# Adaptive-norm multi-head attention with a residual, followed by a GRU layer

A Trainium2 kernel in raw Bass, and a series of changes to it. Each change is traced through the code, then its result is given.

The kernel handles 128 sequences of 32 steps as 32 groups of four sequences, and each engine runs its own `body` through `pipeline`: 12 unrolled bodies, a loop over bodies 12 to 31, and an unrolled tail. The `LAG_` constants say how many bodies behind the input each stage runs, so one body touches several groups at once. The tensor engine writes eight PSUM banks, the scalar and vector engines read them, mostly into two- or four-slot SBUF buffers, gpsimd does part of the normalisation and splitting, and the sync queue loads inputs and spreads keys into `k_diag`. After the attention pipeline, `gru_steps` walks the 32 time steps over the same banks, and the sync queue stores the result in pairs of steps. All ordering between engines comes from explicit semaphores, many of which count one increment per group or step.

## The inputs

The reference program's inputs, by name, type and shape:

~~~text
x: float32 [128, 32, 256]
cond_2048: float32 [128, 256]
L0_cond_W_emb: float32 [256, 512]
L0_cond_b_emb: float32 [512]
L0_cond_g_norm: float32 [256]
L0_cond_W_qkv: float32 [256, 768]
L0_cond_g_q: float32 [16]
L0_cond_g_k: float32 [16]
L0_cond_W_out: float32 [256, 256]
L1_cond_W_ih: float32 [256, 768]
L1_cond_W_hh: float32 [256, 768]
L1_cond_b_ih: float32 [768]
L1_cond_b_hh: float32 [768]
~~~

## The kernel

This version passes the check below. Parts that the changes do not touch are left out, as marked.

~~~python
from contextlib import ExitStack
import concourse.bass as bass
from concourse import mybir
F32 = mybir.dt.float32
F32R = mybir.dt.float32r
ALU = mybir.AluOpType
ACT = mybir.ActivationFunctionType
AX_X = mybir.AxisListType.X
P = 128
B, T, D = 128, 32, 256
HEADS, DH = 16, 16
KC = D // P
GB = P // T
NG = B // GB
HC = HEADS // KC
BANK = 512
VW = DH + 1
RMS_EPS = 1e-6
LAG_X = 0
LAG_MOD = 1
LAG_QK = 2
LAG_V = LAG_QKT = 3
LAG_S = 5
LAG_PV = 6
LAG_OUT = 7
LAG_X2T = 8
UNROLL = 4
FIRST_LOOPED = 12
def adaptive_attention_gru(
    nc: bass.Bass, x, cond, w_emb, b_emb, g_norm, w_qkv, g_q, g_k, w_out, w_ih, w_hh, b_ih, b_hh, out,
):
    ctx = ExitStack()
    with ctx:
        def sb(name, shape, dt=F32):
            return ctx.enter_context(nc.sbuf_tensor(name, shape, dt))
        def bank(name):
            return ctx.enter_context(nc.psum_tensor(name, [P, BANK], F32))
        def sem(name):
            return ctx.enter_context(nc.semaphore(name))
# ... lines 40 to 71 left out
        NS = 2 * HEADS + 1
# ... lines 73 to 85 left out
        v_diag = sb("v_diag", [P, 4, GB, HEADS, VW])
        row_max = sb("row_max", [P, 2, HEADS])
        logits = sb("logits", [P, 2, HEADS * T])
        probs = sb("probs", [P, 2, HEADS * T])
        probsT = sb("probsT", [P, 2, HEADS, T])
        inv_sum = sb("inv_sum", [P, 2, HEADS])
        o_sb = sb("o_sb", [P, 2, D])
        oT = sb("oT", [P, 2, D])
        oT_hi = sb("oT_hi", [P, 2, D], F32R)
        oT_lo = sb("oT_lo", [P, 2, D], F32R)
        x2 = sb("x2", [P, 2, D])
        x2T = sb("x2T", [P, KC * T * B])
        pair_hi = sb("pair_hi", [P, 2, KC, 2 * B], F32R)
        pair_lo = sb("pair_lo", [P, 2, KC, 2 * B], F32R)
        freed = k_diag[:, :, :, :, :].rearrange("p s j h k -> p (s j h k)")
        taken = [0]
        def gru_tile(*shape):
            n = 1
            for size in shape:
                n *= size
            flat = freed[:, taken[0]:taken[0] + n]
            taken[0] += n
            names = " ".join("abc"[:len(shape)])
            sizes = {k: v for k, v in zip("abc", shape)}
            return flat.rearrange(f"p ({names}) -> p {names}", **sizes)
        r_g, z_g, omz, rh, npre, n_g, zh, zn = (gru_tile(KC, B) for _ in range(8))
        yT = gru_tile(2, KC, B)
        y_out = gru_tile(2, 2, D)
        banks = [bank(f"bank{i}") for i in range(8)]
        p_xT, p_vx2, p_qkT, p_s, p_o, p_w = banks[0:6]
        p_qk = banks[6:8]
        p_x2T, p_v = p_vx2[:, 0:D], p_vx2[:, D:2 * D]
        x_loaded = [sem(f"x_loaded{i}") for i in range(8)]
        cond_loaded = sem("cond_loaded")
        emb_loaded = sem("emb_loaded")
        vec_loaded = sem("vec_loaded")
        qkv_loaded = sem("qkv_loaded")
        wo_loaded = sem("wo_loaded")
        ih_loaded = sem("ih_loaded")
        hh_loaded = sem("hh_loaded")
        ident_zero = sem("ident_zero")
        ident_ready = sem("ident_ready")
        condT_ps = sem("condT_ps")
        condT_ready = sem("condT_ready")
        emb_ps = sem("emb_ps")
        vec_ps = sem("vec_ps")
        vec_cols_ready = sem("vec_cols_ready")
        vec_ready = sem("vec_ready")
        mod_ready = sem("mod_ready")
        diag_clear = sem("diag_clear")
        ones_ready = sem("ones_ready")
# ... lines 137 to 198 left out
        out_done = [sem("out_done0"), sem("out_done1")]
        def group(base, u, lag, count=NG):
            g = base + (u - lag)
            if isinstance(g, int) and not 0 <= g < count:
                return None
            return g
        def later(g, n):
            return not isinstance(g, int) or g >= n
        def spread(g, slot):
            return (g - slot) * (8 * HC) + 16 * HC
        def pipeline(eng, body, last):
            for i in range(FIRST_LOOPED):
                body(i - i % UNROLL, i % UNROLL)
            with eng.Fori(FIRST_LOOPED // UNROLL, NG // UNROLL) as q:
                for u in range(UNROLL):
                    body(q * UNROLL, u)
            for i in range(NG, last + 1):
                body(i - i % UNROLL, i % UNROLL)
        def norm_columns(n):
            if isinstance(n, int):
                return (0 if n >= LAG_QK else NS - 1), (NS if n < NG else NS - 1)
            return 0, NS
        def gru_bank(pair_slot, chunk, part):
            return banks[4 * pair_slot + 2 * chunk + part]
        def pair_index(base, n):
            return (base // 4) * 2 + n if isinstance(base, int) else turn[0] * 2 + n
        def has_pair(base, n):
            return not isinstance(base, int) or base // 2 + n < T // 2
        def x2T_pair(u):
            return x2T[:, :].rearrange("p (c u n) -> p c u n", c=KC, n=2 * B)[:, :, u, :]
        turn = [0]
        def gru_steps(eng, body):
            for s in range(4):
                body(0, s)
            with eng.Fori(1, T // 4 - 1) as q:
                turn[0] = q
                for s in range(4):
                    body(q * 4, s)
            for s in range(4):
                body(T - 4, s)
        R_COL, Z_COL, IN_COL, HN_COL, SPARE_COL = 0, 2 * B, 0, 2 * B, 3 * B
        block = ctx.enter_context(nc.Block())
        @block.sync
        def _(sp):
            x_groups = x.rearrange("(g b) t d -> (b t) g d", b=GB)
            def load_x(i):
                n = NG // len(x_loaded)
                sp.dma_start(x_in[:, n * i:n * i + n, :], x_groups[:, n * i:n * i + n, :]).then_inc(x_loaded[i], 16)
            sp.dma_start(cond_sb[:, :], cond).then_inc(cond_loaded, 16)
            load_x(0)
            sp.dma_start(stage_w[:, :, :], w_qkv.rearrange("(c p) n -> p c n", p=P)).then_inc(qkv_loaded, 16)
            load_x(1)
            sp.dma_start(stage_wo[:, :, :], w_out.rearrange("(c p) n -> p c n", p=P)).then_inc(wo_loaded, 16)
            load_x(2)
            sp.dma_start(w_hh_sb[:, :, :], w_hh.rearrange("(c p) n -> p c n", p=P)).then_inc(hh_loaded, 16)
            for i in range(3, len(x_loaded)):
                load_x(i)
            sp.wait_ge(wqkv_ready, 1)
            sp.dma_start(stage_w[:, :, :], w_ih.rearrange("(c p) n -> p c n", p=P)).then_inc(ih_loaded, 16)
            sp.wait_ge(ones_ready, 1)
            def body(base, u):
                g = group(base, u, LAG_QKT)
                if g is not None:
                    slot = (u - LAG_QKT) % 2
                    sp.wait_ge(kT_ready, g + 1)
                    for hd in range(HC):
                        rows = slice(DH * hd, DH * hd + DH)
                        sp.dma_start(k_diag[rows, slot, :, hd, :],
                                     kT[rows, slot, :].rearrange("p (j k) -> p j k", k=T)).then_inc(k_diag_ready[slot], 16)
            pipeline(sp, body, NG - 1 + LAG_QKT)
            with sp.Fori(0, T // 4) as q:
                for slot in range(2):
                    sp.wait_ge(y_ready, q * 4 + 2 * slot + 2)
                    sp.wait_ge(x2T_ready, NG)
                    sp.dma_start(out[:, :, :].rearrange("b (u e) d -> b u (e d)", e=2)[:, q * 2 + slot, :],
                                 y_out[:, slot, :, :].rearrange("p e d -> p (e d)")).then_inc(out_done[slot], 16)
            for slot in range(2):
                sp.wait_ge(out_done[slot], 16 * (T // 4))
        @block.gpsimd
        def _(pool):
            pool.memset(ident[:, :], 0.0).then_inc(ident_zero, 1)
            pool.wait_ge(ident_zero, 1)
            pool.affine_select(out=ident[:, :], in_=ident[:, :], compare_op=ALU.not_equal, fill=1.0, base=0,
                               pattern=[[-1, P]], channel_multiplier=1).then_inc(ident_ready, 1)
            LATE_WEIGHTS = NG
            def split_late_weights():
                pool.wait_ge(ih_loaded, 16)
                pool.tensor_copy(wih_hi[:, :, :], stage_w[:, :, :]).then_inc(wih_hi_ready, 1)
                pool.wait_ge(wih_hi_ready, 1)
                pool.tensor_tensor(wih_lo[:, :, :], stage_w[:, :, :], wih_hi[:, :, :].bitcast(F32),
                                   ALU.subtract).then_inc(wih_ready, 1)
            def body(base, u):
                g = group(base, u, LAG_MOD)
                if g is not None:
                    slot = (u - LAG_MOD) % 2
                    shift = mod_shift[:, :, g, :].unsqueeze(3).broadcast_to([P, KC, GB, T])
                    pool.wait_ge(xmod_ready, g + 1)
                    if later(g, 2):
                        pool.wait_ge(xn_lo_ready, g - 1)
# ... lines 298 to 318 left out
                if n is not None:
# ... lines 320 to 324 left out
                    pool.wait_ge(newton_step, 3 * n + 1)
                    pool.tensor_tensor(b, a, ms4[:, nslot, lo:hi], ALU.mult).then_inc(newton_step, 1)
                    pool.wait_ge(newton_step, 3 * n + 2)
                    pool.tensor_tensor(a, threes[:, lo:hi], b, ALU.subtract).then_inc(newton_step, 1)
                    pool.wait_ge(newton_step, 3 * n + 3)
                    if later(n, 2):
                        pool.wait_ge(xhat_ready, min(n - 1, NG) if isinstance(n, int) else n - 1)
                        if later(n, 2 + LAG_QK):
                            pool.wait_ge(qkn_ready, n - 1 - LAG_QK)
                    pool.tensor_tensor(rs[:, nslot, lo:hi], a, y0, ALU.mult).then_inc(rs_ready, 1)
                if isinstance(base, int) and base + u == LATE_WEIGHTS:
                    split_late_weights()
            pool.memset(threes[:, :], 3.0).then_inc(threes_ready, 1)
            pool.wait_ge(threes_ready, 1)
            pool.wait_ge(mod_ready, 1)
            pipeline(pool, body, NG - 1 + LAG_OUT)
            pool.wait_ge(x2T_ready, NG)
            def split_pair(u, slot):
                pool.wait_ge(pair_hi_ready, u + 1)
                pool.tensor_tensor(pair_lo[:, slot, :, :], x2T_pair(u), pair_hi[:, slot, :, :].bitcast(F32),
                                   ALU.subtract).then_inc(pair_lo_ready, 1)
# ... lines 346 to 364 left out
        def _(act):
            act.dma_start(w_emb_sb[:, :, :], w_emb.rearrange("(c p) n -> p c n", p=P)).then_inc(emb_loaded, 16)
            for row, vector in ((0, b_ih), (6, b_hh), (12, b_emb), (16, g_norm)):
                n = vector.shape[0] // P
                act.dma_start(vec_rows[row:row + n, :], vector.rearrange("(n p) -> n p", p=P)).then_inc(vec_loaded, 16)
            for row, gain in ((18, g_q), (19, g_k)):
                act.dma_start(vec_rows[row:row + 1, :].rearrange("o (h d) -> o h d", d=DH),
                              gain.unsqueeze(0).unsqueeze(0).broadcast_to([1, HC, DH])).then_inc(vec_loaded, 16)
            act.preload_act_table_set("natural_log_exp_and_others")
            act.wait_ge(vec_ps, 1)
            act.copy(vec_cols[:, :], p_o[:, 0:20]).then_inc(vec_cols_ready, 1)
            act.wait_ge(condT_ps, 1)
            act.copy(h[:, 1, :, :], p_w[:, 0:KC * B].rearrange("p (c b) -> p c b", c=KC)).then_inc(condT_ready, 1)
            act.wait_ge(qkv_loaded, 16)
            act.copy(wqkv_hi[:, :, :], stage_w[:, :, :]).then_inc(wqkv_hi_ready, 1)
            def body(base, u):
                m = group(base, u, LAG_MOD)
# ... lines 382 to 387 left out
                if n is not None:
                    if isinstance(n, int):
                        if n % 4 == 0:
                            act.wait_ge(x_loaded[n // 4], 16)
                        if n == FIRST_LOOPED - 1:
                            for loaded in x_loaded[FIRST_LOOPED // 4:]:
                                act.wait_ge(loaded, 16)
                    if later(n, 2):
                        act.wait_ge(ms4_ready, n - 1)
                    if later(n, 1):
                        act.wait_ge(ssx_ready, n)
                g = group(base, u, LAG_PV)
                if g is not None:
                    slot = (u - LAG_PV) % 2
# ... lines 402 to 405 left out
                if m is not None:
                    mslot = (u - LAG_MOD) % 2
                    act.activation(xhat[:, mslot, :], x_in[:, m, :], ACT.Copy,
                                   scale=rs[:, mslot, NS - 1:NS]).then_inc(xhat_ready, 1)
                if n is not None:
                    act.activation(square_x[:, :], x_in[:, n, :], ACT.Square, scale=(DH / D) ** 0.5,
                                   accum_out=ss[:, nslot, NS - 1:NS]).then_inc(ssx_ready, 1)
                g = group(base, u, LAG_QK)
                if g is not None:
                    act.wait_ge(qk_ps, g + 1)
                    if later(g, 1):
                        act.wait_ge(ssqk_ready, g)
                    act.activation(square_qk[:, :], p_qk[(u - LAG_QK) % 2][:, :], ACT.Square).then_inc(sq_ready, 1)
                g = group(base, u, LAG_OUT)
                if g is not None:
                    slot = (u - LAG_OUT) % 2
                    act.wait_ge(oT_ready, g + 1)
                    if later(g, 2):
                        act.wait_ge(w_ps, g - 1)
                    act.copy(oT_hi[:, slot, :].rearrange("p (c b t) -> p b c t", c=KC, b=GB),
                             oT[:, slot, :].rearrange("p (b c t) -> p b c t", c=KC, b=GB))\
                       .then_inc(oT_hi_ready, 1)
                def values(sequences):
                    for b in sequences:
                        rows = slice(T * b, T * b + T)
                        last = act.copy(v_diag[rows, (u - LAG_V) % 4, b, :, 0:DH],
                                        p_v[rows, :].rearrange("p (h d) -> p h d", h=HEADS))
                    return last
                v = group(base, u, LAG_V)
                if v is not None:
                    act.wait_ge(v_ps, v + 1)
                    if later(v, 4):
                        act.wait_ge(o_ps, v - 3)
                    if isinstance(v, int) and v == 0:
                        act.wait_ge(ones_ready, 2)
                d = group(base, u, LAG_X2T)
                if d is not None:
                    act.wait_ge(x2T_ps, d + 1)
                if v is not None:
                    values(range(0, 2))
                if d is not None:
                    act.copy(x2T[:, :].rearrange("p (c t g b) -> p c t g b", c=KC, t=T, b=GB)[:, :, :, d, :],
                             p_x2T.rearrange("p (c b t) -> p c t b", c=KC, b=GB)).then_inc(x2T_ready, 1)
                if m is not None:
                    slot = (u - LAG_MOD) % 2
                    act.wait_ge(xn_ready, m + 1)
                    if later(m, 2):
                        act.wait_ge(v_ps, m - 1)
                    act.copy(xn_hi[:, slot, :], xn[:, slot, :]).then_inc(xn_hi_ready, 1)
                n = group(base, u, LAG_X, NG + LAG_QK)
                if n is not None:
                    lo, hi = norm_columns(n)
                    act.wait_ge(ms4_ready, n + 1)
                    act.activation(ln_ms[:, nslot, lo:hi], ms4[:, nslot, lo:hi], ACT.Ln).then_inc(ln_ready, 1)
                    act.wait_ge(ln_ready, n + 1)
                    if later(n, 2):
                        act.wait_ge(rs_ready, n - 1)
                    act.activation(rs0[:, nslot, lo:hi], ln_ms[:, nslot, lo:hi], ACT.Exp,
                                   scale=-0.5).then_inc(rs0_ready, 1)
                if v is not None:
                    values(range(2, GB)).then_inc(v_ready, 1)
                g = group(base, u, LAG_QKT)
                if g is not None:
                    slot = (u - LAG_QKT) % 2
                    act.wait_ge(qkT_ps, g + 1)
                    if later(g, 2):
                        act.wait_ge(k_diag_ready[slot], spread(g - 2, slot))
                    act.copy(kT[:, slot, :], p_qkT[:, D:2 * D]).then_inc(kT_ready, 1)
                    if later(g, 4):
                        act.wait_ge(s_ps, g - 3)
                    act.activation(qT[:, (u - LAG_QKT) % 4, :], p_qkT[:, 0:D], ACT.Copy,
                                   scale=gqk[:, 0:1]).then_inc(qT_ready, 1)
            act.wait_ge(vec_ready, 1)
            pipeline(act, body, NG - 1 + LAG_X2T)
            act.preload_act_table(ACT.Sigmoid)
            act.wait_ge(gru_bias_ready, 1)
            act.wait_ge(x2T_ready, NG)
            def split_pair(u, slot):
                act.copy(pair_hi[:, slot, :, :], x2T_pair(u)).then_inc(pair_hi_ready, 1)
            split_pair(0, 0)
            split_pair(1, 1)
# ... lines 487 to 506 left out
        def _(dve):
# ... lines 508 to 522 left out
            for c in range(KC):
                last = dve.tensor_scalar(mod_shift[:, c, :, :].rearrange("p g b -> p (g b)"),
                                         p_s[:, (KC + c) * B:(KC + c) * B + B], bemb[:, KC + c:KC + c + 1], None,
                                         ALU.add)
            last.then_inc(mod_ready, 1)
            dve.wait_ge(mod_ready, 1)
            dve.wait_ge(wqkv_hi_ready, 1)
            dve.tensor_tensor(wqkv_lo[:, :, :], stage_w[:, :, :], wqkv_hi[:, :, :].bitcast(F32),
                              ALU.subtract).then_inc(wqkv_ready, 1)
            def output_weights():
                dve.wait_ge(wo_loaded, 16)
                dve.wait_ge(ident_ready, 1)
                for c in range(KC):
                    last = dve.tensor_tensor(stage_wo[:, c, c * P:c * P + P], stage_wo[:, c, c * P:c * P + P],
                                             ident[:, :], ALU.add)
                last.then_inc(wo_sum, 1)
                dve.wait_ge(wo_sum, 1)
                dve.tensor_copy(wo_hi[:, :, :], stage_wo[:, :, :]).then_inc(wo_hi_ready, 1)
                dve.wait_ge(wo_hi_ready, 1)
                dve.tensor_tensor(wo_lo[:, :, :], stage_wo[:, :, :], wo_hi[:, :, :].bitcast(F32),
                                  ALU.subtract).then_inc(wo_ready, 1)
            def gru_biases():
                dve.tensor_tensor(bsum[:, :], bih[:, 0:2 * KC], bhh[:, 0:2 * KC], ALU.add).then_inc(gru_bias, 1)
                dve.wait_ge(gru_bias, 1)
                dve.tensor_scalar(bneg[:, :], bsum[:, :], -1.0, None, ALU.mult).then_inc(gru_bias_ready, 1)
            def body(base, u):
                o = group(base, u, LAG_OUT)
                if o is not None:
                    slot = (u - LAG_OUT) % 2
                    o_heads = p_o[:, 0:GB * HEADS // 4 * VW].rearrange("p (n f) -> p n f", f=VW)
                    dve.wait_ge(o_ps, o + 1)
                    dve.reciprocal(inv_sum[:, slot, :], o_heads[:, :, DH]).then_inc(inv_ready, 1)
                    dve.wait_ge(inv_ready, o + 1)
                    dve.tensor_tensor(o_sb[:, slot, :].rearrange("p (n d) -> p n d", d=DH), o_heads[:, :, 0:DH],
                                      inv_sum[:, slot, :].unsqueeze(2).broadcast_to([P, HEADS, DH]),
                                      ALU.mult).then_inc(o_ready, 1)
                g = group(base, u, LAG_PV)
                if g is not None:
                    slot = (u - LAG_PV) % 2
# ... lines 562 to 566 left out
                if o is not None:
                    slot = (u - LAG_OUT) % 2
                    dve.wait_ge(o_ready, o + 1)
                    if later(o, 2):
                        dve.wait_ge(oT_lo_ready, o - 1)
                    dve.transpose(oT[:, slot, :], o_sb[:, slot, :]).then_inc(oT_ready, 1)
                g = group(base, u, LAG_MOD)
                if g is not None:
                    slot = (u - LAG_MOD) % 2
                    dve.wait_ge(xT_ps, g + 1)
                    if later(g, 2):
                        dve.wait_ge(xn_ready, g - 1)
                    dve.tensor_tensor(xmod[:, slot, :].rearrange("p (c b t) -> p c b t", c=KC, b=GB),
                                      p_xT[:, 0:D].rearrange("p (c b t) -> p c b t", c=KC, b=GB),
                                      mod_scale[:, :, g, :].unsqueeze(3).broadcast_to([P, KC, GB, T]),
                                      ALU.mult).then_inc(xmod_ready, 1)
                g = group(base, u, LAG_QKT)
                if g is not None:
                    slot = (u - LAG_QKT) % 2
                    dve.wait_ge(rs_ready, g + LAG_QK + 1)
                    if later(g, 2):
                        dve.wait_ge(qkT_ps, g - 1)
                    dve.tensor_tensor(qkn[:, slot, :].rearrange("p (h d) -> p h d", d=DH),
                                      p_qk[slot][:, :].rearrange("p (h d) -> p h d", d=DH),
                                      rs[:, (u - 1) % 2, 0:2 * HEADS].unsqueeze(2).broadcast_to([P, 2 * HEADS, DH]),
                                      ALU.mult).then_inc(qkn_ready, 1)
                g = group(base, u, LAG_QK)
                nslot = u % 2
                if g is not None:
                    dve.wait_ge(sq_ready, g + 1)
                    dve.tensor_reduce(ss[:, nslot, 0:2 * HEADS],
                                      square_qk[:, :].rearrange("p (h d) -> p h d", d=DH),
                                      AX_X, ALU.add).then_inc(ssqk_ready, 1)
                n = group(base, u, LAG_X, NG + LAG_QK)
                if n is not None:
                    lo, hi = norm_columns(n)
                    if g is not None:
                        dve.wait_ge(ssqk_ready, g + 1)
                    if lo < NS - 1 < hi or g is None:
                        dve.wait_ge(ssx_ready, n + 1)
                    if later(n, 2):
# ... lines 608 to 616 left out
                if o is not None:
                    slot = (u - LAG_OUT) % 2
                    dve.wait_ge(w_ps, o + 1)
                    if later(o, 2):
                        dve.wait_ge(x2T_ps, o - 1)
                    dve.tensor_tensor(x2[:, slot, :], p_w[:, 0:D], x_in[:, o, :], ALU.add).then_inc(x2_ready, 1)
                if g is not None:
                    slot = (u - LAG_S) % 2
# ... lines 625 to 635 left out
            def store_step(t, s, pair_slot):
                dve.wait_ge(y_ps, t + 1)
                if s % 2 == 0 and later(t, 4):
                    dve.wait_ge(out_done[s // 2], (t - s) * 4)
                for c in range(KC):
                    last = dve.tensor_copy(y_out[:, s // 2, s % 2, c * P:c * P + P],
                                    gru_bank(pair_slot, c, 1)[:, SPARE_COL:SPARE_COL + P])
                last.then_inc(y_ready, 1)
# ... lines 644 to 667 left out
        def _(pe):
            def products(dst, hi, lo, whi, wlo, start=True):
                terms = [(a[c], w[c]) for c in range(KC) for a, w in ((hi, whi), (hi, wlo), (lo, whi))]
                for i, (a, w) in enumerate(terms):
                    last = pe.matmul(dst, a, w, start=start and i == 0, stop=i == len(terms) - 1,
                                     skip_group_check=True)
                return last
            pe.wait_ge(ident_ready, 1)
            pe.wait_ge(vec_loaded, 16 * 6)
            pe.transpose(p_o[:, 0:20], vec_rows[:, :], ident[0:20, 0:20]).then_inc(vec_ps, 1)
            pe.wait_ge(cond_loaded, 16)
            for c in range(KC):
                last = pe.transpose(p_w[:, c * B:c * B + B], cond_sb[:, c * P:c * P + P], ident[:, :])
            last.then_inc(condT_ps, 1)
            pe.wait_ge(condT_ready, 1)
            pe.wait_ge(emb_loaded, 16)
            for m in range(2 * KC):
                for c in range(KC):
                    last = pe.matmul(p_s[:, m * B:m * B + B], w_emb_sb[:, c, m * P:m * P + P], h[:, 1, c, :],
                                     start=c == 0, stop=c == KC - 1)
            last.then_inc(emb_ps, 1)
            def projection_input(u, lag):
                slot = (u - lag) % 2
                return ([xn_hi[:, slot, c * P:c * P + P] for c in range(KC)],
                        [xn_lo[:, slot, c * P:c * P + P] for c in range(KC)])
            def body(base, u):
                g = group(base, u, LAG_QK)
                if g is not None:
                    pe.wait_ge(xn_lo_ready, g + 1)
                    if isinstance(g, int) and g == 0:
                        pe.wait_ge(wqkv_ready, 1)
                    if later(g, 2):
                        pe.wait_ge(qkn_ready, g - 1)
                    hi, lo = projection_input(u, LAG_QK)
                    products(p_qk[(u - LAG_QK) % 2][:, :], hi, lo, [wqkv_hi[:, c, 0:2 * D] for c in range(KC)],
                             [wqkv_lo[:, c, 0:2 * D] for c in range(KC)]).then_inc(qk_ps, 1)
                g = group(base, u, LAG_MOD)
                if g is not None:
                    pe.wait_ge(xhat_ready, g + 1)
                    if later(g, 1):
                        pe.wait_ge(xmod_ready, g)
                    for c in range(KC):
                        last = pe.transpose(p_xT[:, c * P:c * P + P], xhat[:, (u - LAG_MOD) % 2, c * P:c * P + P],
                                            ident[:, :])
                    last.then_inc(xT_ps, 1)
                g = group(base, u, LAG_V)
                d = group(base, u, LAG_X2T)
                if not isinstance(base, int):
                    pe.wait_ge(v_ready, g)
                elif base + u > LAG_V:
                    pe.wait_ge(v_ready, min(base + u - LAG_V, NG))
                if d is not None:
                    if later(d, 1):
                        pe.wait_ge(x2T_ready, d)
                    pe.wait_ge(x2_ready, d + 1)
                    for c in range(KC):
                        last = pe.transpose(p_x2T[:, c * P:c * P + P], x2[:, (u - LAG_X2T) % 2, c * P:c * P + P],
                                            ident[:, :])
                    last.then_inc(x2T_ps, 1)
                if g is not None:
                    hi, lo = projection_input(u, LAG_V)
                    products(p_v, hi, lo, [wqkv_hi[:, c, 2 * D:3 * D] for c in range(KC)],
                             [wqkv_lo[:, c, 2 * D:3 * D] for c in range(KC)]).then_inc(v_ps, 1)
                g = group(base, u, LAG_S)
                if g is not None:
                    slot = (u - LAG_S) % 2
                    pe.wait_ge(k_diag_ready[slot], spread(g, slot))
                    pe.wait_ge(qT_ready, g + 1)
                    if later(g, 1):
                        pe.wait_ge(logits_ready, g)
                    for c in range(KC):
                        for b in range(GB):
                            last = pe.matmul(p_s[T * b:T * b + T, c * D:c * D + D],
                                             qT[:, (u - LAG_S) % 4, c * P + T * b:c * P + T * b + T],
                                             k_diag[:, slot, GB * c + b, :, :].rearrange("p h k -> p (h k)"),
                                             start=True, stop=True)
                    last.then_inc(s_ps, 1)
                g = group(base, u, LAG_QKT)
                if g is not None:
                    slot = (u - LAG_QKT) % 2
# ... lines 748 to 750 left out
                    for m in range(2 * KC):
                        last = pe.transpose(p_qkT[:, m * P:m * P + P], qkn[:, slot, m * P:m * P + P], ident[:, :])
                    last.then_inc(qkT_ps, 1)
                g = group(base, u, LAG_OUT)
                if g is not None:
                    slot = (u - LAG_OUT) % 2
                    pe.wait_ge(oT_lo_ready, g + 1)
                    if isinstance(g, int) and g == 0:
                        pe.wait_ge(wo_ready, 1)
                    if later(g, 1):
                        pe.wait_ge(x2_ready, g)
                    products(p_w[:, 0:D], [oT_hi[:, slot, c * P:c * P + P] for c in range(KC)],
                             [oT_lo[:, slot, c * P:c * P + P] for c in range(KC)],
                             [wo_hi[:, c, :] for c in range(KC)], [wo_lo[:, c, :] for c in range(KC)])\
                        .then_inc(w_ps, 1)
                g = group(base, u, LAG_PV)
                if g is not None:
                    pe.wait_ge(probsT_ready, g + 1)
                    pe.wait_ge(v_ready, g + 1)
                    if later(g, 1):
                        pe.wait_ge(o_ready, g)
                    for hq in range(HEADS // 4):
                        for j in range(4):
                            c, e = hq // 2, hq % 2
                            head = HC * c + 2 * j + e
                            dst = p_o[32 * j:32 * j + 32, 0:GB * HEADS // 4 * VW]\
                                .rearrange("p (b n f) -> p b n f", b=GB, f=VW)[:, :, hq, :]
                            last = pe.matmul(dst, probsT[:, (u - LAG_PV) % 2, head, :],
                                             v_diag[:, (u - LAG_PV) % 4, :, head, :], start=True, stop=True)
                    last.then_inc(o_ps, 1)
            pe.wait_ge(mod_ready, 1)
            pipeline(pe, body, NG - 1 + LAG_X2T)
            def gate(weights, name, c):
                col = "rzn".index(name) * D + c * P
                return [weights[:, k, col:col + P] for k in range(KC)]
            def input_gates(slot, c, part):
                xhi = [pair_hi[:, slot, k, :] for k in range(KC)]
                xlo = [pair_lo[:, slot, k, :] for k in range(KC)]
                for name, col in ((("r", R_COL), ("z", Z_COL)), (("n", IN_COL),))[part]:
                    whi, wlo = gate(wih_hi, name, c), gate(wih_lo, name, c)
                    dst = gru_bank(slot, c, part)[:, col:col + 2 * B]
                    products(dst, whi, wlo, xhi, xlo, start=name != "z")
            def state_gates(s, c, k):
                slot, e = s // 2, s % 2
                rz, xnh = gru_bank(slot, c, 0), gru_bank(slot, c, 1)
                moving = h[:, (s + 1) % 2, k, :]
                for name, dst in (("z", rz[:, Z_COL + e * B:Z_COL + e * B + B]), ("n", xnh[:, HN_COL:HN_COL + B]),
                                  ("r", rz[:, R_COL + e * B:R_COL + e * B + B])):
                    last = pe.matmul(dst, gate(w_hh_sb, name, c)[k], moving, start=name == "n" and k == 0,
                                     stop=k == KC - 1, skip_group_check=True)
                return last
            def output_transposes(t, s, slot):
                pe.wait_ge(yT_ready, t + 1)
                if later(t, 1):
                    pe.wait_ge(y_ready, t)
                for c in range(KC):
                    last = pe.transpose(gru_bank(slot, c, 1)[:, SPARE_COL:SPARE_COL + P], yT[:, s % 2, c, :],
                                        ident[:, :])
                last.then_inc(y_ps, 1)
            pe.wait_ge(pair_lo_ready, 1)
            pe.wait_ge(x2T_ready, NG)
            pe.wait_ge(wih_ready, 1)
            pe.wait_ge(hh_loaded, 16)
            for c in range(KC):
                for part in range(2):
                    input_gates(0, c, part)
            def step(base, s):
                t = base + s
                slot, e = s // 2, s % 2
                if later(t, 1):
                    pe.wait_ge(h_ready[0], t)
                state_gates(s, 0, 0)
                if later(t, 1):
                    pe.wait_ge(h_ready[1], t)
                state_gates(s, 0, 1).then_inc(gates_ps[0], 1)
                state_gates(s, 1, 0)
                state_gates(s, 1, 1).then_inc(gates_ps[1], 1)
                if later(t, 1):
                    output_transposes(t - 1, (s - 1) % 4, 1 - slot)
                if has_pair(base, s // 2 + 1):
                    pe.wait_ge(pair_lo_ready, pair_index(base, s // 2 + 1) + 1)
                    input_gates(1 - slot, e, 0)
                    if later(t, 1):
                        pe.wait_ge(y_ready, t)
                    input_gates(1 - slot, e, 1)
            gru_steps(pe, step)
            output_transposes(T - 1, 3, 0)
_INS = ['x', 'cond_2048', 'L0_cond_W_emb', 'L0_cond_b_emb', 'L0_cond_g_norm', 'L0_cond_W_qkv', 'L0_cond_g_q',
        'L0_cond_g_k', 'L0_cond_W_out', 'L1_cond_W_ih', 'L1_cond_W_hh', 'L1_cond_b_ih', 'L1_cond_b_hh']
_OUTS = [((B, T, D), 'float32')]
def kernel(**inputs):
# ... lines 842 to 847 left out
    for name in _INS:
        a = _np.ascontiguousarray(inputs[name])
        arrays[f"in_{name}_dram"] = a
        args.append(nc.dram_tensor(f"in_{name}_dram", a.shape, _mybir.dt.from_np(a.dtype), kind="ExternalInput").ap())
    for i, (shape, dtype) in enumerate(_OUTS):
        dt = _mybir.dt.from_np(_np.dtype(dtype))
        args.append(nc.dram_tensor(f"out_{i}_dram", shape, dt, kind="ExternalOutput").ap())
# ... lines 855 to 858 left out
~~~

## The check

Each version is built for the chip and then run in the instruction-level simulator with its race detector on. The run must end, and the outputs must be finite and agree with the reference within bounds. A version can fail by a data race (a PSUM bank conflict among them), a semaphore race, a deadlock, NaN or inf, wrong values, a read of memory that it has not written, or a refusal by the build. The simulator fills memory that was never written with NaN and refuses most reads of bytes that still belong to an earlier tile.

## Change 1, to the kernel above

~~~diff
--- before.py
+++ after.py
@@ -112,9 +112,9 @@
         yT = gru_tile(2, KC, B)
         y_out = gru_tile(2, 2, D)
         banks = [bank(f"bank{i}") for i in range(8)]
-        p_xT, p_vx2, p_qkT, p_s, p_o, p_w = banks[0:6]
+        p_T, p_v, p_qkT, p_s, p_o, p_w = banks[0:6]
         p_qk = banks[6:8]
-        p_x2T, p_v = p_vx2[:, 0:D], p_vx2[:, D:2 * D]
+        p_xT, p_x2T = p_T[:, 0:D], p_T[:, D:2 * D]
         x_loaded = [sem(f"x_loaded{i}") for i in range(8)]
         cond_loaded = sem("cond_loaded")
         emb_loaded = sem("emb_loaded")
@@ -416,6 +416,9 @@
                     if later(g, 1):
                         act.wait_ge(ssqk_ready, g)
                     act.activation(square_qk[:, :], p_qk[(u - LAG_QK) % 2][:, :], ACT.Square).then_inc(sq_ready, 1)
+                d = group(base, u, LAG_X2T)
+                if d is not None:
+                    act.wait_ge(x2T_ps, d + 1)
                 g = group(base, u, LAG_OUT)
                 if g is not None:
                     slot = (u - LAG_OUT) % 2
@@ -425,11 +428,14 @@
                     act.copy(oT_hi[:, slot, :].rearrange("p (c b t) -> p b c t", c=KC, b=GB),
                              oT[:, slot, :].rearrange("p (b c t) -> p b c t", c=KC, b=GB))\
                        .then_inc(oT_hi_ready, 1)
+                if d is not None:
+                    act.copy(x2T[:, :].rearrange("p (c t g b) -> p c t g b", c=KC, t=T, b=GB)[:, :, :, d, :],
+                             p_x2T.rearrange("p (c b t) -> p c t b", c=KC, b=GB)).then_inc(x2T_ready, 1)
                 def values(sequences):
                     for b in sequences:
                         rows = slice(T * b, T * b + T)
                         last = act.copy(v_diag[rows, (u - LAG_V) % 4, b, :, 0:DH],
-                                        p_v[rows, :].rearrange("p (h d) -> p h d", h=HEADS))
+                                        p_v[rows, 0:D].rearrange("p (h d) -> p h d", h=HEADS))
                     return last
                 v = group(base, u, LAG_V)
                 if v is not None:
@@ -438,14 +444,7 @@
                         act.wait_ge(o_ps, v - 3)
                     if isinstance(v, int) and v == 0:
                         act.wait_ge(ones_ready, 2)
-                d = group(base, u, LAG_X2T)
-                if d is not None:
-                    act.wait_ge(x2T_ps, d + 1)
-                if v is not None:
                     values(range(0, 2))
-                if d is not None:
-                    act.copy(x2T[:, :].rearrange("p (c t g b) -> p c t g b", c=KC, t=T, b=GB)[:, :, :, d, :],
-                             p_x2T.rearrange("p (c b t) -> p c t b", c=KC, b=GB)).then_inc(x2T_ready, 1)
                 if m is not None:
                     slot = (u - LAG_MOD) % 2
                     act.wait_ge(xn_ready, m + 1)
@@ -577,7 +576,7 @@
                     if later(g, 2):
                         dve.wait_ge(xn_ready, g - 1)
                     dve.tensor_tensor(xmod[:, slot, :].rearrange("p (c b t) -> p c b t", c=KC, b=GB),
-                                      p_xT[:, 0:D].rearrange("p (c b t) -> p c b t", c=KC, b=GB),
+                                      p_xT.rearrange("p (c b t) -> p c b t", c=KC, b=GB),
                                       mod_scale[:, :, g, :].unsqueeze(3).broadcast_to([P, KC, GB, T]),
                                       ALU.mult).then_inc(xmod_ready, 1)
                 g = group(base, u, LAG_QKT)
@@ -702,31 +701,35 @@
                     products(p_qk[(u - LAG_QK) % 2][:, :], hi, lo, [wqkv_hi[:, c, 0:2 * D] for c in range(KC)],
                              [wqkv_lo[:, c, 0:2 * D] for c in range(KC)]).then_inc(qk_ps, 1)
                 g = group(base, u, LAG_MOD)
+                d = group(base, u, LAG_X2T)
+                if g is not None or d is not None:
+                    if isinstance(base, int):
+                        i = base + u
+                        if i > LAG_MOD:
+                            pe.wait_ge(xmod_ready, min(i - LAG_MOD, NG))
+                        if i > LAG_X2T:
+                            pe.wait_ge(x2T_ready, i - LAG_X2T)
+                    else:
+                        pe.wait_ge(xmod_ready, g)
+                        pe.wait_ge(x2T_ready, d)
                 if g is not None:
                     pe.wait_ge(xhat_ready, g + 1)
-                    if later(g, 1):
-                        pe.wait_ge(xmod_ready, g)
                     for c in range(KC):
                         last = pe.transpose(p_xT[:, c * P:c * P + P], xhat[:, (u - LAG_MOD) % 2, c * P:c * P + P],
                                             ident[:, :])
                     last.then_inc(xT_ps, 1)
-                g = group(base, u, LAG_V)
-                d = group(base, u, LAG_X2T)
-                if not isinstance(base, int):
-                    pe.wait_ge(v_ready, g)
-                elif base + u > LAG_V:
-                    pe.wait_ge(v_ready, min(base + u - LAG_V, NG))
                 if d is not None:
-                    if later(d, 1):
-                        pe.wait_ge(x2T_ready, d)
                     pe.wait_ge(x2_ready, d + 1)
                     for c in range(KC):
                         last = pe.transpose(p_x2T[:, c * P:c * P + P], x2[:, (u - LAG_X2T) % 2, c * P:c * P + P],
                                             ident[:, :])
                     last.then_inc(x2T_ps, 1)
-                if g is not None:
+                g = group(base, u, LAG_V)
+                if g is not None:
+                    if later(g, 1):
+                        pe.wait_ge(v_ready, g)
                     hi, lo = projection_input(u, LAG_V)
-                    products(p_v, hi, lo, [wqkv_hi[:, c, 2 * D:3 * D] for c in range(KC)],
+                    products(p_v[:, 0:D], hi, lo, [wqkv_hi[:, c, 2 * D:3 * D] for c in range(KC)],
                              [wqkv_lo[:, c, 2 * D:3 * D] for c in range(KC)]).then_inc(v_ps, 1)
                 g = group(base, u, LAG_S)
                 if g is not None:
~~~

The change puts p_xT and p_x2T in one bank, gives p_v its own bank, and reorders the waits and copies around them. Two things are to be checked: whether the transposes into p_x2T and the scalar engine's read of it stay apart from the vector engine's read of p_xT, and whether every x2T_ps and x2T_ready wait can be met in the new order.

`p_T` is one bank: `p_xT` views its columns 0 to 255 and `p_x2T` columns 256 to 511. In body 8 the tensor engine transposes group 7 into `p_xT` and raises `xT_ps` to 8. It then needs only `pe.wait_ge(x2_ready, d + 1)`, a count of 1 from the vector engine's body 7, to transpose group 0 into `p_x2T`.

The vector engine's `xmod` product of group 7 starts on `dve.wait_ge(xT_ps, g + 1)`. That count covers the first two transposes and not the second two, and `xn_ready` at 6 concerns an older group. The product therefore reads the bank while the second pair may be writing it. The Trainium skill's PSUM page calls this a collision in one bank and quadrant, disjoint columns included. The scalar engine's copy of `p_x2T` is equally unordered against that read, but it waits for `x2T_ps`, so the transposes come first.

The counts close no circle: `x2T_ps` at 1 rests on `x2_ready` from body 7, and `x2T_ready` at 1 is asked in body 9.

Verdict: it fails with a data race.

Result: the version failed with a data race.

~~~text
PsumBankConflict: PSUM bank conflict (core 0): DVE READ(bank0) and the earlier PE WRITE(bank0) both use PSUM bank 0, partitions 0-31, and nothing orders them: the earlier instruction is PE instruction #183 and engine DVE is only synchronized with PE instructions through #181. Two engines may not access one 2048-byte PSUM bank within the same 32-partition quadrant at the same time, reads included and whether or not their bytes overlap (here partitions 0-127 on PE and 0-127 on DVE): the bank is one single-ported RAM per partition and the hardware does not arbitrate. On trn2 the NEFF runs to completion and NRT reports TRAINIUM_NC_ERROR_TYPE_PSUM_COLLISION (NRT_EXEC_COMPLETED_WITH_ERR, code 1004), a colliding read can return corrupted data and a colliding Activation or DVE write is mostly dropped; measured for every pairing of a PE write, an Activation read or write and a DVE read or write in one block, clean across quadrants and across banks. Order the two with a semaphore wait, or put them on different banks. (neuron-cc's scheduler fences such pairs, in a pass concourse does not run; Tile serializes the accesses to each PSUM bank.)
[cut]
~~~

## Change 2, to the kernel above

~~~diff
--- before.py
+++ after.py
@@ -702,10 +702,19 @@
                     products(p_qk[(u - LAG_QK) % 2][:, :], hi, lo, [wqkv_hi[:, c, 0:2 * D] for c in range(KC)],
                              [wqkv_lo[:, c, 0:2 * D] for c in range(KC)]).then_inc(qk_ps, 1)
                 g = group(base, u, LAG_MOD)
+                d = group(base, u, LAG_X2T)
+                if g is not None or d is not None:
+                    if isinstance(base, int):
+                        i = base + u
+                        if i > LAG_MOD:
+                            pe.wait_ge(xmod_ready, min(i - LAG_MOD, NG))
+                        if i > LAG_X2T:
+                            pe.wait_ge(x2T_ready, i - LAG_X2T)
+                    else:
+                        pe.wait_ge(xmod_ready, g)
+                        pe.wait_ge(x2T_ready, d)
                 if g is not None:
                     pe.wait_ge(xhat_ready, g + 1)
-                    if later(g, 1):
-                        pe.wait_ge(xmod_ready, g)
                     for c in range(KC):
                         last = pe.transpose(p_xT[:, c * P:c * P + P], xhat[:, (u - LAG_MOD) % 2, c * P:c * P + P],
                                             ident[:, :])
~~~

The change gathers the xmod_ready wait and an added x2T_ready wait ahead of the p_xT transposes in the tensor engine's body. Two things are to be checked: whether x2T_ready can reach the awaited count without work that the tensor engine issues after that wait, and whether the xmod_ready count still covers each overwrite of p_xT in the prologue, loop and tail.

In body 9, the first with `i > LAG_X2T`, the new line asks `x2T_ready` for 1, the scalar engine's copy of group 0 in its body 8. That copy follows `v_ps` at 6, `x2T_ps` at 1 and `oT_ready` at 2. The tensor engine issues the first two in body 8, and the vector engine's `oT` of group 1 rests on `o_ps` at 2, issued in body 7. The same count of `x2T_ready` was already asked further down body 9, so the only tensor work newly held back is the pair of transposes that raises `xT_ps` to 9. The vector engine awaits that in its body 9, behind the `oT` of its body 8. Later bodies shift every number by one, so the wait can be met.

`xmod_ready` rises once per group. Group g is transposed in body g + 1, and the prologue asks i - 1, the loop `g`, and body 32 min(31, 32) = 31. Each equals g, so group g - 1 has been read out of `p_xT`. Body 1 makes the first write and needs no wait. Bodies 33 to 39 ask 32, the full total, whose last increment rests on the transposes of body 32, and write no `p_xT`.

Verdict: it passes the check.

Result: the version passed the check.

## Change 3, to the kernel above

~~~diff
--- before.py
+++ after.py
@@ -246,12 +246,18 @@
                 sp.dma_start(x_in[:, n * i:n * i + n, :], x_groups[:, n * i:n * i + n, :]).then_inc(x_loaded[i], 16)
             sp.dma_start(cond_sb[:, :], cond).then_inc(cond_loaded, 16)
             load_x(0)
-            sp.dma_start(stage_w[:, :, :], w_qkv.rearrange("(c p) n -> p c n", p=P)).then_inc(qkv_loaded, 16)
+            for row, vector in ((12, b_emb), (16, g_norm), (0, b_ih), (6, b_hh)):
+                n = vector.shape[0] // P
+                sp.dma_start(vec_rows[row:row + n, :], vector.rearrange("(n p) -> n p", p=P)).then_inc(vec_loaded, 16)
+            for row, gain in ((18, g_q), (19, g_k)):
+                sp.dma_start(vec_rows[row:row + 1, :].rearrange("o (h d) -> o h d", d=DH),
+                             gain.unsqueeze(0).unsqueeze(0).broadcast_to([1, HC, DH])).then_inc(vec_loaded, 16)
             load_x(1)
             sp.dma_start(stage_wo[:, :, :], w_out.rearrange("(c p) n -> p c n", p=P)).then_inc(wo_loaded, 16)
             load_x(2)
+            load_x(3)
             sp.dma_start(w_hh_sb[:, :, :], w_hh.rearrange("(c p) n -> p c n", p=P)).then_inc(hh_loaded, 16)
-            for i in range(3, len(x_loaded)):
+            for i in range(4, len(x_loaded)):
                 load_x(i)
             sp.wait_ge(wqkv_ready, 1)
             sp.dma_start(stage_w[:, :, :], w_ih.rearrange("(c p) n -> p c n", p=P)).then_inc(ih_loaded, 16)
~~~

The change issues the vec_rows loads on the sync queue where w_qkv was loaded into stage_w, and moves load_x(3) ahead of the w_hh load. Two things are to be checked: whether qkv_loaded reaches 16 with w_qkv in stage_w before the wqkv_hi copy, and whether vec_loaded at 16 * 6 means that every write of vec_rows has landed before its transpose.

In the sync stream the load of `w_qkv` with `.then_inc(qkv_loaded, 16)` is deleted, while the scalar engine keeps `act.wait_ge(qkv_loaded, 16)` ahead of its copy of `stage_w` into `wqkv_hi`. That wait has lost its increment, which is one fault. It stands behind the scalar engine's own DMA starts, which have no wait in front of them, so what these do is met first.

The scalar block still loads all six vectors into `vec_rows`, and the sync queue now loads them too. `b_emb`, for one, goes to rows 12 to 15 from both queues, and neither start waits on `vec_loaded`. The Trainium skill's DMA page leaves only a waited completion semaphore to order two DMAs, so these two writes of `vec_rows` race.

The bytes are identical, so the overlap alone need not give wrong values. The count can: twelve loads add 192, and `pe.wait_ge(vec_loaded, 16 * 6)` passes at 96. The first three of these loads on each queue can supply that with rows 18 and 19 still unwritten.

Verdict: it fails with a data race.

Result: the version failed with a data race.

~~~text
RaceCondition: Single-core race (core 0)
WRITE(vec_rows) without proper synchronization with prior op WRITE(vec_rows) that updates vec_loaded to 32, but this WRITE only waited on vec_loaded >= 0. Both are SDMA packets (numbered per (queue, engine) ring, over the whole run, in the order their producers registered them): prior is packets on HWDGE queue of SP (qSPDynamicHW) engines 0,1,2,3 (#2 on engine 0); current is packets on HWDGE queue of Activation (qActDynamicHW) engines 0,1,2,3 (#3 on engine 0): different DMA queues, and nothing but a waited semaphore orders packets across queues. Remedy: wait the earlier DMA's semaphore before  [cut]
[cut]
~~~
